# A change to a kernel

A Trainium2 kernel in Tile for eight cores. Each change is traced through the code before it is run; then its result is given, and at the end why.

## The reference

~~~python
import numpy as np
import jax
import jax.numpy as jnp
def _softmax(x, axis=-1):
    return jax.nn.softmax(x, axis=axis)
def _gelu(x):
    return jax.nn.gelu(x, approximate=True)
def _silu(x):
    return jax.nn.silu(x)
def _sigmoid(x):
    return jax.nn.sigmoid(x)
def _layernorm(x, axis=-1, eps=1e-05):
    m = jnp.mean(x, axis=axis, keepdims=True)
    v = jnp.var(x, axis=axis, keepdims=True)
    return (x - m) / jnp.sqrt(v + eps)
def _scatter_add(tgt, idx, src, axis=0):
    return tgt.at[idx].add(src)
def _segment_sum(src, seg, n):
    return jax.ops.segment_sum(src, seg, n)
kernel_name = 'mk_seq_preln_d1_jaxref_r4_a3904e'
def setup_float32(seed: int=0):
    np.random.seed(seed)
    _w = jnp.asarray
    def _L0_attn_setup():
        import jax, jax.numpy as jnp
        from jax import lax
        import numpy as np
        B, S, D = (4, 512, 256)
        D_INNER, D_STATE, D_CONV = (512, 16, 4)
        def silu(v):
            return v * jax.nn.sigmoid(v)
        key = jax.random.key(0)
        ks = jax.random.split(key, 7)
        return {'x': jax.random.normal(ks[0], (B, S, D), jnp.float32), 'w_in': jax.random.normal(ks[1], (D, 2 * D_INNER), jnp.float32) * 0.02, 'conv_w': jax.random.normal(ks[2], (D_INNER, 1, D_CONV), jnp.float32) * 0.1, 'conv_b': jax.random.normal(ks[3], (D_INNER,), jnp.float32) * 0.01, 'w_B': jax.random.normal(ks[4], (D_INNER, D_STATE), jnp.float32) * 0.02, 'w_C': jax.random.normal(ks[5], (D_STATE, D_INNER), jnp.float32) * 0.02, 'w_out': jax.random.normal(ks[6], (D_INNER, D), jnp.float32) * 0.02}
    _L0_attn_in = _L0_attn_setup()
    def _L0_ffn_setup():
        import jax, jax.numpy as jnp
        import numpy as np
        TOP_K = 2
        key = jax.random.key(0)
        ks = jax.random.split(key, 6)
        B, S, D, E = (8, 1024, 256, 8)
        s = 1.0 / np.sqrt(D)
        return {'x': jax.random.normal(ks[0], (B, S, D), dtype=jnp.float32), 'Wr': jax.random.normal(ks[1], (D, E), dtype=jnp.float32) * s, 'br': jnp.zeros((E,), dtype=jnp.float32), 'W1': jax.random.normal(ks[2], (E, D, D), dtype=jnp.float32) * s, 'b1': jnp.zeros((E, D), dtype=jnp.float32), 'W2': jax.random.normal(ks[3], (E, D, D), dtype=jnp.float32) * s, 'b2': jnp.zeros((E, D), dtype=jnp.float32)}
    _L0_ffn_in = _L0_ffn_setup()
    _d = {'L0_attn_x': _L0_attn_in['x'], 'L0_attn_w_in': _L0_attn_in['w_in'], 'L0_attn_conv_w': _L0_attn_in['conv_w'], 'L0_attn_conv_b': _L0_attn_in['conv_b'], 'L0_attn_w_B': _L0_attn_in['w_B'], 'L0_attn_w_C': _L0_attn_in['w_C'], 'L0_attn_w_out': _L0_attn_in['w_out'], 'L0_ffn_Wr': _L0_ffn_in['Wr'], 'L0_ffn_br': _L0_ffn_in['br'], 'L0_ffn_W1': _L0_ffn_in['W1'], 'L0_ffn_b1': _L0_ffn_in['b1'], 'L0_ffn_W2': _L0_ffn_in['W2'], 'L0_ffn_b2': _L0_ffn_in['b2']}
    _x0 = _d['L0_attn_x']
    _d['L0_attn_x'] = jax.random.normal(jax.random.fold_in(jax.random.key(0), 1), (8, 1024, 256), dtype=_x0.dtype)
    del _x0
    return _d
def reference_float32(L0_attn_x, L0_attn_w_in, L0_attn_conv_w, L0_attn_conv_b, L0_attn_w_B, L0_attn_w_C, L0_attn_w_out, L0_ffn_Wr, L0_ffn_br, L0_ffn_W1, L0_ffn_b1, L0_ffn_W2, L0_ffn_b2):
    def _L0_attn_ref(x, w_in, conv_w, conv_b, w_B, w_C, w_out):
        import jax, jax.numpy as jnp
        from jax import lax
        import numpy as np
        B, S, D = (4, 512, 256)
        D_INNER, D_STATE, D_CONV = (512, 16, 4)
        def silu(v):
            return v * jax.nn.sigmoid(v)
        d_inner = conv_w.shape[0]
        d_conv = conv_w.shape[2]
        xz = x @ w_in
        xp, z = jnp.split(xz, 2, axis=-1)
        xc = lax.conv_general_dilated(xp.transpose(0, 2, 1), conv_w, window_strides=(1,), padding=[(d_conv - 1, 0)], dimension_numbers=('NCH', 'OIH', 'NCH'), feature_group_count=d_inner)
        xc = (xc + conv_b[None, :, None]).transpose(0, 2, 1)
        xc = silu(xc)
        h0 = jnp.zeros((xc.shape[0], w_B.shape[1]), xc.dtype)
        def step(h, xt):
            h = h * 0.9 + 0.1 * (xt @ w_B)
            return (h, h @ w_C)
        _, ys = lax.scan(step, h0, xc.transpose(1, 0, 2))
        y = ys.transpose(1, 0, 2) * silu(z)
        return y @ w_out
    def _L0_ffn_ref(x, Wr, br, W1, b1, W2, b2):
        import jax, jax.numpy as jnp
        import numpy as np
        TOP_K = 2
        k = TOP_K
        scores0 = x[:, 0, :] @ Wr + br
        _, idx = jax.lax.top_k(scores0, k)
        W1g, b1g = (W1[idx], b1[idx])
        W2g, b2g = (W2[idx], b2[idx])
        h = jnp.einsum('bsd,bkde->bkse', x, W1g) + b1g[:, :, None, :]
        h = jax.nn.gelu(h, approximate=False)
        o = jnp.einsum('bkse,bkef->bksf', h, W2g) + b2g[:, :, None, :]
        return jnp.sum(o, axis=1) / k
    x = L0_attn_x
    x = x + _L0_attn_ref(_layernorm(x, axis=-1), L0_attn_w_in, L0_attn_conv_w, L0_attn_conv_b, L0_attn_w_B, L0_attn_w_C, L0_attn_w_out)
    x = x + _L0_ffn_ref(_layernorm(x, axis=-1), L0_ffn_Wr, L0_ffn_br, L0_ffn_W1, L0_ffn_b1, L0_ffn_W2, L0_ffn_b2)
    return x
_drawn_inputs = setup_float32
def setup_float32(seed=0):
    import zlib
    import numpy as np
    out = dict(_drawn_inputs(seed))
    spreads = {'L0_ffn_br': (0.0, 0.1), 'L0_ffn_b1': (0.0, 0.8), 'L0_ffn_b2': (0.0, 2.0)}
    factors = {'L0_attn_w_in': 8.0,
     'L0_attn_conv_w': 8.0,
     'L0_attn_conv_b': 8.0,
     'L0_attn_w_B': 8.0,
     'L0_attn_w_C': 8.0,
     'L0_attn_w_out': 8.0,
     'L0_ffn_Wr': 3.65,
     'L0_ffn_W1': 3.131,
     'L0_ffn_W2': 2.772}
    for name, (base, spread) in spreads.items():
        noise = np.random.default_rng([zlib.crc32(name.encode()), seed]).standard_normal(out[name].shape)
        drawn = base * np.exp(spread * noise) if base else spread * noise
        out[name] = jnp.asarray(drawn.astype(out[name].dtype))
    for name, factor in factors.items():
        out[name] = (out[name] * factor).astype(out[name].dtype)
    return out
def setup_inputs():
    return {k: jnp.asarray(v).astype(jnp.bfloat16) for k, v in setup_float32(0).items()}
def reference(**inputs):
    out = reference_float32(**{k: v.astype(jnp.float32) for k, v in inputs.items()})
    return jax.tree.map(lambda v: v.astype(jnp.bfloat16), out)
~~~

## The kernel

This version passes the check below.

~~~python
import numpy as np
import concourse.bass as bass
from concourse import mybir
from concourse.libnrt import (
    PhysicalAddress,
    get_dma_mask_from_physical,
    logical_to_physical_core_id,
)
F32 = mybir.dt.float32
BF = mybir.dt.bfloat16
U32 = mybir.dt.uint32
ALU = mybir.AluOpType
ACT = mybir.ActivationFunctionType
ENG = mybir.EngineType
S, D, DI, NS, NE = 1024, 256, 512, 16, 8
EPS = 1e-5
def input_shard_spec():
    return {"L0_attn_x": (("core_a", "core_b", "hbm"), None, None)}
def kernel(tc, ins, outs):
    nc = tc.nc
    x, w_in = ins["L0_attn_x"], ins["L0_attn_w_in"]
    conv_w, conv_b = ins["L0_attn_conv_w"], ins["L0_attn_conv_b"]
    w_B, w_C, w_out = ins["L0_attn_w_B"], ins["L0_attn_w_C"], ins["L0_attn_w_out"]
    Wr, br = ins["L0_ffn_Wr"], ins["L0_ffn_br"]
    W1, b1, W2, b2 = (ins["L0_ffn_" + n] for n in ("W1", "b1", "W2", "b2"))
    out = outs[0]
    ident_d = nc.inline_tensor(
        np.concatenate([np.eye(128), np.tile(np.eye(32), (4, 1))], axis=1).astype(np.float32),
        name="ident_tbl",
    )
    with (
        tc.tile_pool(name="const", bufs=1) as cp,
        tc.tile_pool(name="work", bufs=1) as wp,
        tc.tile_pool(name="small", bufs=2) as sp,
        tc.tile_pool(name="ps", bufs=8, space=bass.MemoryType.PSUM) as pp,
    ):
        def psum(dt=F32, n=512):
            return pp.tile([128, n], dt, name="ps", tag="ps")
        xs = [cp.tile([128, 2, D], BF, name=f"x{g}") for g in range(4)]
        xv = x[0].rearrange("(g p j) d -> g p j d", g=4, p=128)
        wi = cp.tile([128, 2, 2 * DI], BF, name="wi")
        wiv = w_in.rearrange("(k p) n -> p k n", p=128)
        nc.sync.dma_start(out=xs[0][:], in_=xv[0])
        nc.scalar.dma_start(out=xs[1][:], in_=xv[1])
        nc.sync.dma_start(out=wi[:, :, 0:DI], in_=wiv[:, :, 0:DI])
        nc.scalar.dma_start(out=wi[:, :, DI:], in_=wiv[:, :, DI:])
        nc.sync.dma_start(out=xs[2][:], in_=xv[2])
        nc.sync.dma_start(out=xs[3][:], in_=xv[3])
        ident_f = cp.tile([128, 160], F32, name="ident_f")
        nc.gpsimd.dma_start(out=ident_f[:], in_=ident_d[:])
        cw = cp.tile([128, 4, 4], BF, name="cw")
        nc.gpsimd.dma_start(out=cw[:], in_=conv_w.rearrange("(m p) o k -> p m (o k)", p=128))
        cb = cp.tile([128, 4], BF, name="cb")
        wB = cp.tile([128, 4, 32], BF, name="wB")
        nc.vector.memset(wB[:], 0.0)
        for m in range(4):
            ps_ = slice(32 * m, 32 * m + 32)
            nc.gpsimd.dma_start(
                out=cb[ps_, :],
                in_=conv_b[128 * m : 128 * m + 128].rearrange("(g i) -> i g", g=4),
                allow_slow_non_contiguous=True,
            )
            nc.gpsimd.dma_start(
                out=wB[ps_, :, 0:NS],
                in_=w_B[128 * m : 128 * m + 128, :].rearrange("(g i) s -> i g s", g=4),
            )
        wC = cp.tile([128, DI], BF, name="wC")
        nc.vector.memset(wC[:], 0.0)
        for q in range(4):
            nc.sync.dma_start(out=wC[32 * q : 32 * q + NS, :], in_=w_C[:, :])
        wo = cp.tile([128, 4, D], BF, name="wo")
        nc.sync.dma_start(out=wo[:], in_=w_out.rearrange("(m p) d -> p m d", p=128))
        wr = cp.tile([128, 2, NE], BF, name="wr")
        nc.sync.dma_start(out=wr[:], in_=Wr.rearrange("(k p) e -> p k e", p=128))
        brs = cp.tile([1, NE], BF, name="brs")
        nc.sync.dma_start(out=brs[:], in_=br[None, :])
        ident = cp.tile([128, 128], BF, name="ident")
        nc.vector.tensor_copy(ident[:], ident_f[:, 0:128])
        m32 = cp.tile([128, 32], BF, name="m32")
        nc.vector.tensor_copy(m32[:], ident_f[:, 128:160])
        cwf = cp.tile([128, 4, 4], F32, name="cwf")
        nc.vector.tensor_copy(cwf[:], cw[:])
        cbf = cp.tile([128, 4], F32, name="cbf")
        nc.vector.tensor_copy(cbf[:], cb[:])
        dg = cp.tile([128, 16, 32], BF, name="dg")
        for i in range(16):
            nc.vector.tensor_scalar(
                out=dg[:, i, :], in0=m32[:], scalar1=cwf[:, i // 4, i % 4 : i % 4 + 1],
                scalar2=None, op0=ALU.mult,
            )
        nhalf = cp.tile([128, 2], F32, name="nhalf")
        nc.vector.memset(nhalf[:], -0.5)
        decay = cp.tile([128, 512], F32, name="decay")
        nc.vector.memset(decay[:], 0.9)
        xnT = wp.tile([128, 2, S], BF, name="xnT")
        x1nT = wp.tile([128, 2, S], BF, name="x1nT")
        xpT = wp.tile([128, 4, S + 3], BF, name="xpT")
        nc.vector.memset(xpT[:, :, 0:3], 0.0)
        h = [wp.tile([128, 512], BF, name=f"h{i}") for i in range(2)]
        x1 = [wp.tile([128, 2, D], BF, name=f"x1_{g}") for g in range(4)]
        x1b = [wp.tile([128, 2, D], BF, name=f"x1b_{g}") for g in range(4)]
        w1s = wp.tile([128, 2, 2, D], BF, name="w1s")
        w2s = wp.tile([128, 2, 2, D], BF, name="w2s")
        b1s = wp.tile([128, 2, 2], BF, name="b1s")
        b2s = wp.tile([128, 2, D], BF, name="b2s")
        b2h = wp.tile([128, D], F32, name="b2h")
        mine = [wp.tile([128, 2, D], BF, name=f"mine{g}") for g in range(4)]
        recv = [wp.tile([128, 8, 2 * D], BF, name=f"recv{g}") for g in range(4)]
        def layernorm_T(src, dst, g):
            st = sp.tile([128, 2, 6], F32, name="st")
            mv = sp.tile([128, 2, 2], F32, name="mv")
            for j in range(2):
                nc.vector.bn_stats(out=st[:, j, :], in_=src[:, j, :])
            for j in range(2):
                nc.vector.bn_aggr(out=mv[:, j, :], in_=st[:, j, :])
            ve = sp.tile([128, 2], F32, name="ve")
            nc.vector.tensor_scalar(out=ve[:], in0=mv[:, :, 1], scalar1=EPS, scalar2=None, op0=ALU.add)
            rs = sp.tile([128, 2], F32, name="rs")
            nc.gpsimd.tensor_tensor(out=rs[:], in0=ve[:], in1=nhalf[:], op=ALU.pow)
            xn = sp.tile([128, 2, D], BF, name="xn")
            for j in range(2):
                nc.vector.tensor_scalar(
                    out=xn[:, j, :], in0=src[:, j, :], scalar1=mv[:, j, 0:1],
                    scalar2=rs[:, j : j + 1], op0=ALU.subtract, op1=ALU.mult,
                )
            pt = psum(BF, 1024)
            ptv = pt[:, 0:512].rearrange("p (k j c) -> p k j c", k=2, j=2)
            for j in range(2):
                for k in range(2):
                    nc.tensor.transpose(ptv[:, k, j, :], xn[:, j, 128 * k : 128 * k + 128], ident[:])
            for k in range(2):
                nc.vector.tensor_copy(
                    dst[:, k, 256 * g : 256 * g + 256].rearrange("p (c j) -> p c j", j=2),
                    ptv[:, k].rearrange("p j c -> p c j"),
                )
        def stage1(hf):
            for g in (2 * hf, 2 * hf + 1):
                layernorm_T(xs[g], xnT, g)
            t0 = 512 * hf
            sz = sp.tile([128, 4, 512], BF, name="sz")
            for m in range(4):
                ps = psum()
                for k in range(2):
                    nc.tensor.matmul(ps[:], wi[:, k, 128 * m : 128 * m + 128],
                                     xnT[:, k, t0 : t0 + 512], start=k == 0, stop=k == 1)
                nc.vector.tensor_copy(xpT[:, m, 3 + t0 : 3 + t0 + 512], ps[:])
            for m in range(4):
                ps = psum()
                for k in range(2):
                    nc.tensor.matmul(ps[:], wi[:, k, DI + 128 * m : DI + 128 * m + 128],
                                     xnT[:, k, t0 : t0 + 512], start=k == 0, stop=k == 1)
                nc.scalar.activation(sz[:, m, :], ps[:], ACT.Silu)
            cps = [psum() for _ in range(4)]
            for kk in range(4):
                for g in range(4):
                    for m in range(4):
                        r = slice(32 * g, 32 * g + 32)
                        nc.tensor.matmul(
                            cps[g][32 * m : 32 * m + 32, :], dg[r, 4 * m + kk, :],
                            xpT[r, m, t0 + kk : t0 + kk + 512], start=kk == 0, stop=kk == 3,
                        )
            xc = sp.tile([128, 4, 512], BF, name="xc")
            for g in range(4):
                nc.scalar.activation(xc[:, g, :], cps[g][:], ACT.Silu, bias=cbf[:, g : g + 1])
            ups = psum()
            for g in range(4):
                nc.tensor.matmul(ups[32 * g : 32 * g + 32, :], wB[:, g, :], xc[:, g, :], start=True, stop=True)
            nc.vector.tensor_tensor_scan(
                out=h[hf][:], data0=decay[:], data1=ups[:],
                initial=0.0 if hf == 0 else h[0][:, 511:512], op0=ALU.mult, op1=ALU.add,
            )
            yT = sp.tile([128, 4, 512], BF, name="yT")
            for m in range(4):
                ps = psum()
                nc.tensor.matmul(ps[:], wC[:, 128 * m : 128 * m + 128], h[hf][:], start=True, stop=True)
                nc.vector.scalar_tensor_tensor(
                    out=yT[:, m, :], in0=ps[:], scalar=0.1, in1=sz[:, m, :], op0=ALU.mult, op1=ALU.mult
                )
            for g in (2 * hf, 2 * hf + 1):
                ps = psum()
                for j in range(2):
                    for m in range(4):
                        yv = yT[:, m, 256 * (g % 2) : 256 * (g % 2) + 256].rearrange("p (c j) -> p j c", j=2)
                        nc.tensor.matmul(ps[:, 256 * j : 256 * j + 256], yv[:, j, :], wo[:, m, :],
                                         start=m == 0, stop=m == 3)
                nc.vector.tensor_tensor(
                    out=x1[g][:].rearrange("p j d -> p (j d)"), in0=ps[:],
                    in1=xs[g][:].rearrange("p j d -> p (j d)"), op=ALU.add,
                )
                layernorm_T(x1[g], x1nT, g)
        def route():
            ps = psum()
            for k in range(2):
                nc.tensor.matmul(ps[0:1, 0:NE], x1nT[:, k, 0:1], wr[:, k, :], start=k == 0, stop=k == 1)
            sc = sp.tile([1, NE], F32, name="sc")
            nc.vector.tensor_tensor(out=sc[:], in0=ps[0:1, 0:NE], in1=brs[:], op=ALU.add)
            mx = sp.tile([1, 8], F32, name="mx")
            ix = sp.tile([1, 8], U32, name="ix")
            nc.vector.max_with_indices(mx[:], ix[:], sc[:])
            for e in range(2):
                r = nc.sync.value_load(ix[0:1, e : e + 1], min_val=0, max_val=NE - 1)
                nc.sync.dma_start(out=w1s[:, e], in_=W1[bass.ds(r, 1)].rearrange("o (k p) n -> p (o k) n", p=128))
                nc.sync.dma_start(out=b1s[:, e], in_=b1[bass.ds(r, 1)].rearrange("o (m p) -> p (o m)", p=128),
                                  allow_slow_non_contiguous=True)
            for e in range(2):
                r = nc.gpsimd.value_load(ix[0:1, e : e + 1], min_val=0, max_val=NE - 1)
                nc.gpsimd.dma_start(out=w2s[:, e], in_=W2[bass.ds(r, 1)].rearrange("o (k p) n -> p (o k) n", p=128))
                nc.gpsimd.dma_start(out=b2s[:, e], in_=b2[bass.ds(r, 1)].to_broadcast([128, D]))
            nc.vector.tensor_tensor(out=b2h[:], in0=b2s[:, 0], in1=b2s[:, 1], op=ALU.add)
            nc.vector.tensor_scalar(out=b2h[:], in0=b2h[:], scalar1=0.5, scalar2=None, op0=ALU.mult)
        def stage2(hf, tcc):
            t0 = 512 * hf
            hT = sp.tile([128, 2, 2, 512], BF, name="hT")
            b1f = sp.tile([128, 2, 2], F32, name="b1f")
            nc.vector.tensor_copy(b1f[:], b1s[:])
            for e in range(2):
                for m in range(2):
                    ps = psum()
                    for k in range(2):
                        nc.tensor.matmul(ps[:], w1s[:, e, k, 128 * m : 128 * m + 128],
                                         x1nT[:, k, t0 : t0 + 512], start=k == 0, stop=k == 1)
                    nc.scalar.activation(hT[:, e, m, :], ps[:], ACT.Gelu, bias=b1f[:, e, m : m + 1])
            for g in (2 * hf, 2 * hf + 1):
                for j in range(2):
                    nc.gpsimd.tensor_tensor(out=x1b[g][:, j, :], in0=x1[g][:, j, :], in1=b2h[:], op=ALU.add)
                ps = psum()
                for j in range(2):
                    for e in range(2):
                        for k in range(2):
                            hv = hT[:, e, k, 256 * (g % 2) : 256 * (g % 2) + 256].rearrange("p (c j) -> p j c", j=2)
                            nc.tensor.matmul(ps[:, 256 * j : 256 * j + 256], hv[:, j, :], w2s[:, e, k, :],
                                             start=(e, k) == (0, 0), stop=(e, k) == (1, 1))
                nc.vector.scalar_tensor_tensor(
                    out=mine[g][:].rearrange("p j d -> p (j d)"), in0=ps[:], scalar=0.5,
                    in1=x1b[g][:].rearrange("p j d -> p (j d)"), op0=ALU.mult, op1=ALU.add,
                )
                send(g, tcc)
        ov = out.rearrange("b (g p j) d -> g p b (j d)", g=4, p=128)
        def send(g, tcc):
            mv_ = mine[g][:].rearrange("p j d -> p (j d)")
            for arm in tc.SwitchCoreId([ENG.Pool, ENG.SP], n=128):
                rank = arm.logical % 8
                root = logical_to_physical_core_id(arm.logical - rank, arm.node_id_4)
                pa = PhysicalAddress.from_phys(root, node_id=arm.pa.node_id)
                if rank:
                    tcc.remote_dma(
                        recv[g][:, rank, :], mv_, remote_sem=tcc.sems[g],
                        pid=pa.pnc, routing_id=pa.rid,
                        dma_engine_mask=get_dma_mask_from_physical(arm.pa.phys, root),
                    )
                else:
                    tcc.wait_entry_barrier(synchronizes=[])
                    total = 0
                    for r in range(1, 8):
                        src = logical_to_physical_core_id(arm.logical + r, arm.node_id_4)
                        total += get_dma_mask_from_physical(src, root).bit_count()
                    tcc.wait_inc(tcc.sems[g], total, acquire=[recv[g][:]])
                    nc.sync.dma_start(out=ov[g][:, 0, :], in_=mv_)
                    nc.sync.dma_start(out=ov[g][:, 1:8, :], in_=recv[g][:, 1:8, :])
        stage1(0)
        route()
        stage1(1)
        with tc.collective(replica_groups=[list(range(8))], shared_outs=[r[:] for r in recv], sems=4) as tcc:
            stage2(0, tcc)
            stage2(1, tcc)
~~~

## The check

Each version is built for the chip and then run in the instruction-level simulator with its race detector on. The run must end, and the outputs must be finite and agree with the reference within bounds. A version can fail by a data race, a semaphore race, a deadlock, NaN or inf, wrong values, a read of memory that it has not written, or a refusal by the build. The simulator fills memory that was never written with NaN and refuses most reads of bytes that still belong to an earlier tile. Tile gives a tile its slot at its first write; tiles of one tag take their slots in the order in which the code first writes them, while other ready work may be reordered; a deadlock over slots is found when the kernel is built.

## Change 1, to the kernel above

~~~diff
--- before.py
+++ after.py
@@ -1,4 +1,3 @@
-import numpy as np
 import concourse.bass as bass
 from concourse import mybir
 from concourse.libnrt import (
@@ -6,14 +5,19 @@
     get_dma_mask_from_physical,
     logical_to_physical_core_id,
 )
+from concourse.masks import make_identity
 F32 = mybir.dt.float32
+I32 = mybir.dt.int32
 BF = mybir.dt.bfloat16
 U32 = mybir.dt.uint32
 ALU = mybir.AluOpType
 ACT = mybir.ActivationFunctionType
+AX = mybir.AxisListType
 ENG = mybir.EngineType
 S, D, DI, NS, NE = 1024, 256, 512, 16, 8
 EPS = 1e-5
+RSQRT_SEED = 0x5F3759DF
+CHUNKS = [(0, 1), (2, 3)]
 def input_shard_spec():
     return {"L0_attn_x": (("core_a", "core_b", "hbm"), None, None)}
 def kernel(tc, ins, outs):
@@ -24,174 +28,234 @@
     Wr, br = ins["L0_ffn_Wr"], ins["L0_ffn_br"]
     W1, b1, W2, b2 = (ins["L0_ffn_" + n] for n in ("W1", "b1", "W2", "b2"))
     out = outs[0]
-    ident_d = nc.inline_tensor(
-        np.concatenate([np.eye(128), np.tile(np.eye(32), (4, 1))], axis=1).astype(np.float32),
-        name="ident_tbl",
-    )
+    chunk_of = {g: c for c, gs in enumerate(CHUNKS) for g in gs}
+    NC = len(CHUNKS)
+    width = [256 * len(gs) for gs in CHUNKS]
     with (
         tc.tile_pool(name="const", bufs=1) as cp,
-        tc.tile_pool(name="work", bufs=1) as wp,
-        tc.tile_pool(name="small", bufs=2) as sp,
+        tc.tile_pool(name="small", bufs=4) as sp,
         tc.tile_pool(name="ps", bufs=8, space=bass.MemoryType.PSUM) as pp,
     ):
         def psum(dt=F32, n=512):
             return pp.tile([128, n], dt, name="ps", tag="ps")
-        xs = [cp.tile([128, 2, D], BF, name=f"x{g}") for g in range(4)]
+        def ctile(shape, dt, name):
+            return cp.tile(shape, dt, name=name)
+        recv = [ctile([128, 8, 2 * D], BF, f"recv{g}") for g in range(4)]
+        xs = [ctile([128, 2, D], BF, f"x{g}") for g in range(4)]
+        wi = [ctile([128, 2, DI], BF, f"wi{i}") for i in range(2)]
+        cw = ctile([128, 4, 4], BF, "cw")
+        cb16 = ctile([16, 32], BF, "cb16")
+        wB = ctile([128, 4, 32], BF, "wB")
+        wC = ctile([128, DI], BF, "wC")
+        wo = ctile([128, 4, D], BF, "wo")
+        wr = ctile([128, 2, NE], BF, "wr")
+        brs = ctile([1, NE], BF, "brs")
+        ident = ctile([128, 128], BF, "ident")
+        m32 = ctile([128, 32], BF, "m32")
+        cbf = ctile([128, 4], F32, "cbf")
+        dg = ctile([128, 16, 32], BF, "dg")
+        nhalf = ctile([128, 2], F32, "nhalf")
+        decay = ctile([128, 512], F32, "decay")
+        warm = ctile([128, 512], BF, "warm")
+        ones = ctile([128, 128], BF, "ones")
+        xnT = [ctile([128, 2, w], BF, f"xnT{c}") for c, w in enumerate(width)]
+        x1nT = [ctile([128, 2, w], BF, f"x1nT{c}") for c, w in enumerate(width)]
+        xpT = [[ctile([128, w + 3], BF, f"xpT{c}_{m}") for m in range(4)] for c, w in enumerate(width)]
+        sz = [[ctile([128, w], BF, f"sz{c}_{m}") for m in range(4)] for c, w in enumerate(width)]
+        xc = [[ctile([128, w], BF, f"xc{c}_{m}") for m in range(4)] for c, w in enumerate(width)]
+        yT = [[ctile([128, 256], BF, f"yT{g}_{m}") for m in range(4)] for g in range(4)]
+        hT = [[ctile([128, w], BF, f"hT{c}_{i}") for i in range(4)] for c, w in enumerate(width)]
+        h = [ctile([128, w], BF, f"h{c}") for c, w in enumerate(width)]
+        x1 = [ctile([128, 2, D], BF, f"x1_{g}") for g in range(4)]
+        mine = [ctile([128, 2, D], BF, f"mine{g}") for g in range(4)]
+        w1s = [ctile([128, 2, D], BF, f"w1s{e}") for e in range(2)]
+        w2s = [ctile([128, 2, D], BF, f"w2s{e}") for e in range(2)]
+        b12 = ctile([128, 2 * D], BF, "b12")
+        b1f = ctile([128, 2, 2], F32, "b1f")
+        st = [ctile([128, 2, 6], F32, f"st{i}") for i in range(8)]
+        mv = [ctile([128, 2, 2], F32, f"mv{i}") for i in range(8)]
+        rs = [ctile([128, 2], F32, f"rs{i}") for i in range(8)]
+        xn = [ctile([128, 2, D], BF, f"xn{i}") for i in range(8)]
+        cps, sbank, ups = {}, {}, {}
         xv = x[0].rearrange("(g p j) d -> g p j d", g=4, p=128)
-        wi = cp.tile([128, 2, 2 * DI], BF, name="wi")
         wiv = w_in.rearrange("(k p) n -> p k n", p=128)
-        nc.sync.dma_start(out=xs[0][:], in_=xv[0])
-        nc.scalar.dma_start(out=xs[1][:], in_=xv[1])
-        nc.sync.dma_start(out=wi[:, :, 0:DI], in_=wiv[:, :, 0:DI])
-        nc.scalar.dma_start(out=wi[:, :, DI:], in_=wiv[:, :, DI:])
-        nc.sync.dma_start(out=xs[2][:], in_=xv[2])
-        nc.sync.dma_start(out=xs[3][:], in_=xv[3])
-        ident_f = cp.tile([128, 160], F32, name="ident_f")
-        nc.gpsimd.dma_start(out=ident_f[:], in_=ident_d[:])
-        cw = cp.tile([128, 4, 4], BF, name="cw")
-        nc.gpsimd.dma_start(out=cw[:], in_=conv_w.rearrange("(m p) o k -> p m (o k)", p=128))
-        cb = cp.tile([128, 4], BF, name="cb")
-        wB = cp.tile([128, 4, 32], BF, name="wB")
-        nc.vector.memset(wB[:], 0.0)
-        for m in range(4):
-            ps_ = slice(32 * m, 32 * m + 32)
-            nc.gpsimd.dma_start(
-                out=cb[ps_, :],
-                in_=conv_b[128 * m : 128 * m + 128].rearrange("(g i) -> i g", g=4),
-                allow_slow_non_contiguous=True,
+        def loads():
+            nc.sync.dma_start(out=xs[0][:], in_=xv[0])
+            nc.scalar.dma_start(out=xs[1][:], in_=xv[1])
+            nc.sync.dma_start(out=wi[0][:], in_=wiv[:, :, 0:DI])
+            nc.scalar.dma_start(out=wi[1][:], in_=wiv[:, :, DI:])
+            nc.sync.dma_start(out=cw[:], in_=conv_w.rearrange("(m p) o k -> p m (o k)", p=128))
+            nc.sync.dma_start(out=xs[2][:], in_=xv[2])
+            nc.sync.dma_start(out=xs[3][:], in_=xv[3])
+            nc.sync.dma_start(out=cb16[:], in_=conv_b.rearrange("(r i) -> r i", i=32))
+            for m in range(4):
+                nc.sync.dma_start(
+                    out=wB[32 * m : 32 * m + 32, :, 0:NS],
+                    in_=w_B[128 * m : 128 * m + 128, :].rearrange("(g i) s -> i g s", g=4),
+                )
+            for q in range(4):
+                nc.sync.dma_start(out=wC[32 * q : 32 * q + NS, :], in_=w_C[:, :])
+            nc.sync.dma_start(out=wo[:], in_=w_out.rearrange("(m p) d -> p m d", p=128))
+            nc.sync.dma_start(out=wr[:], in_=Wr.rearrange("(k p) e -> p k e", p=128))
+            nc.sync.dma_start(out=brs[:], in_=br[None, :])
+        def setup():
+            nc.vector.memset(warm[:], 0.0)
+            nc.vector.memset(wB[:], 0.0)
+            nc.vector.memset(nhalf[:], -0.5)
+            nc.vector.memset(wC[:], 0.0)
+            nc.vector.memset(decay[:], 0.9)
+            nc.vector.memset(ones[:], 1.0)
+            nc.vector.memset(b12[:], 0.0)
+            make_identity(nc, ident[:])
+            for m in range(4):
+                nc.vector.memset(xpT[0][m][:, 0:3], 0.0)
+            with nc.allow_low_precision("0/1 mask"):
+                nc.vector.tensor_reduce(
+                    out=m32[:], in_=ident[:].rearrange("p (q c) -> p c q", q=4), axis=AX.X, op=ALU.add
+                )
+        def warmup(n):
+            ps = psum()
+            for _ in range(n):
+                nc.tensor.matmul(ps[:], warm[:, 0:128], warm[:], start=True, stop=True)
+        def diag():
+            nc.gpsimd.tensor_tensor(
+                out=dg[:], in0=m32[:].unsqueeze(1).to_broadcast([128, 16, 32]),
+                in1=cw[:].rearrange("p m k -> p (m k)").unsqueeze(2).to_broadcast([128, 16, 32]),
+                op=ALU.mult,
             )
-            nc.gpsimd.dma_start(
-                out=wB[ps_, :, 0:NS],
-                in_=w_B[128 * m : 128 * m + 128, :].rearrange("(g i) s -> i g s", g=4),
-            )
-        wC = cp.tile([128, DI], BF, name="wC")
-        nc.vector.memset(wC[:], 0.0)
-        for q in range(4):
-            nc.sync.dma_start(out=wC[32 * q : 32 * q + NS, :], in_=w_C[:, :])
-        wo = cp.tile([128, 4, D], BF, name="wo")
-        nc.sync.dma_start(out=wo[:], in_=w_out.rearrange("(m p) d -> p m d", p=128))
-        wr = cp.tile([128, 2, NE], BF, name="wr")
-        nc.sync.dma_start(out=wr[:], in_=Wr.rearrange("(k p) e -> p k e", p=128))
-        brs = cp.tile([1, NE], BF, name="brs")
-        nc.sync.dma_start(out=brs[:], in_=br[None, :])
-        ident = cp.tile([128, 128], BF, name="ident")
-        nc.vector.tensor_copy(ident[:], ident_f[:, 0:128])
-        m32 = cp.tile([128, 32], BF, name="m32")
-        nc.vector.tensor_copy(m32[:], ident_f[:, 128:160])
-        cwf = cp.tile([128, 4, 4], F32, name="cwf")
-        nc.vector.tensor_copy(cwf[:], cw[:])
-        cbf = cp.tile([128, 4], F32, name="cbf")
-        nc.vector.tensor_copy(cbf[:], cb[:])
-        dg = cp.tile([128, 16, 32], BF, name="dg")
-        for i in range(16):
-            nc.vector.tensor_scalar(
-                out=dg[:, i, :], in0=m32[:], scalar1=cwf[:, i // 4, i % 4 : i % 4 + 1],
-                scalar2=None, op0=ALU.mult,
-            )
-        nhalf = cp.tile([128, 2], F32, name="nhalf")
-        nc.vector.memset(nhalf[:], -0.5)
-        decay = cp.tile([128, 512], F32, name="decay")
-        nc.vector.memset(decay[:], 0.9)
-        xnT = wp.tile([128, 2, S], BF, name="xnT")
-        x1nT = wp.tile([128, 2, S], BF, name="x1nT")
-        xpT = wp.tile([128, 4, S + 3], BF, name="xpT")
-        nc.vector.memset(xpT[:, :, 0:3], 0.0)
-        h = [wp.tile([128, 512], BF, name=f"h{i}") for i in range(2)]
-        x1 = [wp.tile([128, 2, D], BF, name=f"x1_{g}") for g in range(4)]
-        x1b = [wp.tile([128, 2, D], BF, name=f"x1b_{g}") for g in range(4)]
-        w1s = wp.tile([128, 2, 2, D], BF, name="w1s")
-        w2s = wp.tile([128, 2, 2, D], BF, name="w2s")
-        b1s = wp.tile([128, 2, 2], BF, name="b1s")
-        b2s = wp.tile([128, 2, D], BF, name="b2s")
-        b2h = wp.tile([128, D], F32, name="b2h")
-        mine = [wp.tile([128, 2, D], BF, name=f"mine{g}") for g in range(4)]
-        recv = [wp.tile([128, 8, 2 * D], BF, name=f"recv{g}") for g in range(4)]
-        def layernorm_T(src, dst, g):
-            st = sp.tile([128, 2, 6], F32, name="st")
-            mv = sp.tile([128, 2, 2], F32, name="mv")
-            for j in range(2):
-                nc.vector.bn_stats(out=st[:, j, :], in_=src[:, j, :])
-            for j in range(2):
-                nc.vector.bn_aggr(out=mv[:, j, :], in_=st[:, j, :])
+        def conv_bias():
+            ps = psum()
+            for m in range(4):
+                nc.tensor.matmul(ps[32 * m : 32 * m + 32, 0:4], cb16[:, :], ident[0:16, 4 * m : 4 * m + 4],
+                                 start=True, stop=True)
+            nc.vector.tensor_copy(cbf[:], ps[:, 0:4])
+        def ln_stats(src, i):
+            for j in range(2):
+                nc.vector.bn_stats(out=st[i][:, j, :], in_=src[:, j, :])
+            for j in range(2):
+                nc.vector.bn_aggr(out=mv[i][:, j, :], in_=st[i][:, j, :])
+        def rstd_pool(i):
             ve = sp.tile([128, 2], F32, name="ve")
-            nc.vector.tensor_scalar(out=ve[:], in0=mv[:, :, 1], scalar1=EPS, scalar2=None, op0=ALU.add)
-            rs = sp.tile([128, 2], F32, name="rs")
-            nc.gpsimd.tensor_tensor(out=rs[:], in0=ve[:], in1=nhalf[:], op=ALU.pow)
-            xn = sp.tile([128, 2, D], BF, name="xn")
+            nc.vector.tensor_scalar(out=ve[:], in0=mv[i][:, :, 1], scalar1=EPS, scalar2=None, op0=ALU.add)
+            nc.gpsimd.tensor_tensor(out=rs[i][:], in0=ve[:], in1=nhalf[:], op=ALU.pow)
+        def rstd_newton(i):
+            ve = sp.tile([128, 2], F32, name="ve")
+            t = sp.tile([128, 2], F32, name="nt")
+            y = rs[i]
+            nc.vector.tensor_scalar(out=ve[:], in0=mv[i][:, :, 1], scalar1=EPS, scalar2=None, op0=ALU.add)
+            nc.vector.tensor_scalar(out=t[:].bitcast(I32), in0=ve[:].bitcast(I32), scalar1=1, scalar2=None,
+                                    op0=ALU.logical_shift_right)
+            nc.vector.tensor_scalar(out=y[:].bitcast(I32), in0=t[:].bitcast(I32), scalar1=-1,
+                                    scalar2=RSQRT_SEED, op0=ALU.mult, op1=ALU.add)
+            for _ in range(3):
+                nc.vector.scalar_tensor_tensor(out=t[:], in0=y[:], scalar=-0.5, in1=y[:], op0=ALU.mult, op1=ALU.mult)
+                nc.vector.tensor_tensor(out=t[:], in0=t[:], in1=ve[:], op=ALU.mult)
+                nc.vector.scalar_tensor_tensor(out=y[:], in0=t[:], scalar=1.5, in1=y[:], op0=ALU.add, op1=ALU.mult)
+        def ln_apply(src, i):
             for j in range(2):
                 nc.vector.tensor_scalar(
-                    out=xn[:, j, :], in0=src[:, j, :], scalar1=mv[:, j, 0:1],
-                    scalar2=rs[:, j : j + 1], op0=ALU.subtract, op1=ALU.mult,
-                )
-            pt = psum(BF, 1024)
-            ptv = pt[:, 0:512].rearrange("p (k j c) -> p k j c", k=2, j=2)
-            for j in range(2):
-                for k in range(2):
-                    nc.tensor.transpose(ptv[:, k, j, :], xn[:, j, 128 * k : 128 * k + 128], ident[:])
+                    out=xn[i][:, j, :], in0=src[:, j, :], scalar1=mv[i][:, j, 0:1],
+                    scalar2=rs[i][:, j : j + 1], op0=ALU.subtract, op1=ALU.mult,
+                )
+        def ln_apply_pool(src, i):
+            nmr = sp.tile([128, 2], F32, name="nmr")
+            nc.vector.scalar_tensor_tensor(out=nmr[:], in0=mv[i][:, :, 0], scalar=-1.0, in1=rs[i][:],
+                                           op0=ALU.mult, op1=ALU.mult)
+            for j in range(2):
+                nc.gpsimd.tensor_scalar(
+                    out=xn[i][:, j, :], in0=src[:, j, :], scalar1=rs[i][:, j : j + 1],
+                    scalar2=nmr[:, j : j + 1], op0=ALU.mult, op1=ALU.add,
+                )
+        def transposes(dst, g, i, engines):
+            off = 256 * CHUNKS[chunk_of[g]].index(g)
             for k in range(2):
-                nc.vector.tensor_copy(
-                    dst[:, k, 256 * g : 256 * g + 256].rearrange("p (c j) -> p c j", j=2),
-                    ptv[:, k].rearrange("p j c -> p c j"),
-                )
-        def stage1(hf):
-            for g in (2 * hf, 2 * hf + 1):
-                layernorm_T(xs[g], xnT, g)
-            t0 = 512 * hf
-            sz = sp.tile([128, 4, 512], BF, name="sz")
+                pt = psum(BF, 1024)
+                for j in range(2):
+                    nc.tensor.transpose(pt[:, 128 * j : 128 * j + 128], xn[i][:, j, 128 * k : 128 * k + 128], ident[:])
+                d_ = dst[chunk_of[g]][:, k, off : off + 256].rearrange("p (c j) -> p c j", j=2)
+                s_ = pt[:, 0:256].rearrange("p (j c) -> p c j", j=2)
+                if engines[k] == "v":
+                    nc.vector.tensor_copy(d_, s_)
+                else:
+                    nc.scalar.copy(d_, s_)
+        def xp(c, engines):
+            w = width[c]
             for m in range(4):
                 ps = psum()
                 for k in range(2):
-                    nc.tensor.matmul(ps[:], wi[:, k, 128 * m : 128 * m + 128],
-                                     xnT[:, k, t0 : t0 + 512], start=k == 0, stop=k == 1)
-                nc.vector.tensor_copy(xpT[:, m, 3 + t0 : 3 + t0 + 512], ps[:])
+                    nc.tensor.matmul(ps[:, 0:w], wi[0][:, k, 128 * m : 128 * m + 128], xnT[c][:, k, :],
+                                     start=k == 0, stop=k == 1)
+                if c:
+                    nc.gpsimd.tensor_copy(xpT[c][m][:, 0:3], xpT[c - 1][m][:, width[c - 1] : width[c - 1] + 3])
+                if engines[m] == "v":
+                    nc.vector.tensor_copy(xpT[c][m][:, 3 : 3 + w], ps[:, 0:w])
+                else:
+                    nc.scalar.copy(xpT[c][m][:, 3 : 3 + w], ps[:, 0:w])
+        def zz(c):
+            w = width[c]
             for m in range(4):
                 ps = psum()
                 for k in range(2):
-                    nc.tensor.matmul(ps[:], wi[:, k, DI + 128 * m : DI + 128 * m + 128],
-                                     xnT[:, k, t0 : t0 + 512], start=k == 0, stop=k == 1)
-                nc.scalar.activation(sz[:, m, :], ps[:], ACT.Silu)
-            cps = [psum() for _ in range(4)]
+                    nc.tensor.matmul(ps[:, 0:w], wi[1][:, k, 128 * m : 128 * m + 128], xnT[c][:, k, :],
+                                     start=k == 0, stop=k == 1)
+                nc.scalar.activation(sz[c][m][:], ps[:, 0:w], ACT.Silu)
+        def conv(c):
+            w = width[c]
+            cps[c] = [psum() for _ in range(4)]
             for kk in range(4):
                 for g in range(4):
                     for m in range(4):
                         r = slice(32 * g, 32 * g + 32)
                         nc.tensor.matmul(
-                            cps[g][32 * m : 32 * m + 32, :], dg[r, 4 * m + kk, :],
-                            xpT[r, m, t0 + kk : t0 + kk + 512], start=kk == 0, stop=kk == 3,
+                            cps[c][g][32 * m : 32 * m + 32, 0:w], dg[r, 4 * m + kk, :],
+                            xpT[c][m][r, kk : kk + w], start=kk == 0, stop=kk == 3,
                         )
-            xc = sp.tile([128, 4, 512], BF, name="xc")
+        def xc_silu(c):
+            w = width[c]
             for g in range(4):
-                nc.scalar.activation(xc[:, g, :], cps[g][:], ACT.Silu, bias=cbf[:, g : g + 1])
-            ups = psum()
+                nc.scalar.activation(xc[c][g][:], cps[c][g][:, 0:w], ACT.Silu, bias=cbf[:, g : g + 1])
+        def bmm(c):
+            w = width[c]
+            ups[c] = psum()
             for g in range(4):
-                nc.tensor.matmul(ups[32 * g : 32 * g + 32, :], wB[:, g, :], xc[:, g, :], start=True, stop=True)
+                nc.tensor.matmul(ups[c][32 * g : 32 * g + 32, 0:w], wB[:, g, :], xc[c][g][:], start=True, stop=True)
+        def scan(c):
+            w = width[c]
             nc.vector.tensor_tensor_scan(
-                out=h[hf][:], data0=decay[:], data1=ups[:],
-                initial=0.0 if hf == 0 else h[0][:, 511:512], op0=ALU.mult, op1=ALU.add,
+                out=h[c][:], data0=decay[:, 0:w], data1=ups[c][:, 0:w],
+                initial=h[c - 1][:, width[c - 1] - 1 : width[c - 1]] if c else 0.0, op0=ALU.mult, op1=ALU.add,
             )
-            yT = sp.tile([128, 4, 512], BF, name="yT")
-            for m in range(4):
-                ps = psum()
-                nc.tensor.matmul(ps[:], wC[:, 128 * m : 128 * m + 128], h[hf][:], start=True, stop=True)
+        def cmm(c):
+            w = width[c]
+            sbank[c] = [psum() for _ in range(4)]
+            for m in range(4):
+                nc.tensor.matmul(sbank[c][m][:, 0:w], wC[:, 128 * m : 128 * m + 128], h[c][:], start=True, stop=True)
+        def gate(c, g):
+            off = 256 * CHUNKS[c].index(g)
+            for m in range(4):
                 nc.vector.scalar_tensor_tensor(
-                    out=yT[:, m, :], in0=ps[:], scalar=0.1, in1=sz[:, m, :], op0=ALU.mult, op1=ALU.mult
-                )
-            for g in (2 * hf, 2 * hf + 1):
-                ps = psum()
-                for j in range(2):
-                    for m in range(4):
-                        yv = yT[:, m, 256 * (g % 2) : 256 * (g % 2) + 256].rearrange("p (c j) -> p j c", j=2)
-                        nc.tensor.matmul(ps[:, 256 * j : 256 * j + 256], yv[:, j, :], wo[:, m, :],
-                                         start=m == 0, stop=m == 3)
-                nc.vector.tensor_tensor(
-                    out=x1[g][:].rearrange("p j d -> p (j d)"), in0=ps[:],
-                    in1=xs[g][:].rearrange("p j d -> p (j d)"), op=ALU.add,
-                )
-                layernorm_T(x1[g], x1nT, g)
+                    out=yT[g][m][:], in0=sbank[c][m][:, off : off + 256], scalar=0.1,
+                    in1=sz[c][m][:, off : off + 256], op0=ALU.mult, op1=ALU.mult,
+                )
+        def outp(g):
+            ps = psum()
+            for j in range(2):
+                for m in range(4):
+                    yv = yT[g][m][:].rearrange("p (c j) -> p j c", j=2)
+                    nc.tensor.matmul(ps[:, 256 * j : 256 * j + 256], yv[:, j, :], wo[:, m, :],
+                                     start=m == 0, stop=m == 3)
+            nc.vector.tensor_tensor(
+                out=x1[g][:].rearrange("p j d -> p (j d)"), in0=ps[:],
+                in1=xs[g][:].rearrange("p j d -> p (j d)"), op=ALU.add,
+            )
+        def ln2(g):
+            ln_stats(x1[g], 4 + g)
+            rstd_newton(4 + g)
+            ln_apply(x1[g], 4 + g)
         def route():
             ps = psum()
             for k in range(2):
-                nc.tensor.matmul(ps[0:1, 0:NE], x1nT[:, k, 0:1], wr[:, k, :], start=k == 0, stop=k == 1)
+                nc.tensor.matmul(ps[0:1, 0:NE], x1nT[0][:, k, 0:1], wr[:, k, :], start=k == 0, stop=k == 1)
             sc = sp.tile([1, NE], F32, name="sc")
             nc.vector.tensor_tensor(out=sc[:], in0=ps[0:1, 0:NE], in1=brs[:], op=ALU.add)
             mx = sp.tile([1, 8], F32, name="mx")
@@ -199,67 +263,122 @@
             nc.vector.max_with_indices(mx[:], ix[:], sc[:])
             for e in range(2):
                 r = nc.sync.value_load(ix[0:1, e : e + 1], min_val=0, max_val=NE - 1)
-                nc.sync.dma_start(out=w1s[:, e], in_=W1[bass.ds(r, 1)].rearrange("o (k p) n -> p (o k) n", p=128))
-                nc.sync.dma_start(out=b1s[:, e], in_=b1[bass.ds(r, 1)].rearrange("o (m p) -> p (o m)", p=128),
-                                  allow_slow_non_contiguous=True)
+                nc.sync.dma_start(out=w1s[e][:], in_=W1[bass.ds(r, 1)].rearrange("o (k p) n -> p (o k) n", p=128))
+                nc.sync.dma_start(out=b12[e : e + 1, 0:D], in_=b1[bass.ds(r, 1)])
             for e in range(2):
                 r = nc.gpsimd.value_load(ix[0:1, e : e + 1], min_val=0, max_val=NE - 1)
-                nc.gpsimd.dma_start(out=w2s[:, e], in_=W2[bass.ds(r, 1)].rearrange("o (k p) n -> p (o k) n", p=128))
-                nc.gpsimd.dma_start(out=b2s[:, e], in_=b2[bass.ds(r, 1)].to_broadcast([128, D]))
-            nc.vector.tensor_tensor(out=b2h[:], in0=b2s[:, 0], in1=b2s[:, 1], op=ALU.add)
-            nc.vector.tensor_scalar(out=b2h[:], in0=b2h[:], scalar1=0.5, scalar2=None, op0=ALU.mult)
-        def stage2(hf, tcc):
-            t0 = 512 * hf
-            hT = sp.tile([128, 2, 2, 512], BF, name="hT")
-            b1f = sp.tile([128, 2, 2], F32, name="b1f")
-            nc.vector.tensor_copy(b1f[:], b1s[:])
+                nc.gpsimd.dma_start(out=w2s[e][:], in_=W2[bass.ds(r, 1)].rearrange("o (k p) n -> p (o k) n", p=128))
+                nc.gpsimd.dma_start(out=b12[e : e + 1, D:], in_=b2[bass.ds(r, 1)])
+        def b1_bias():
+            ps = psum()
+            for m in range(2):
+                nc.tensor.matmul(ps[:, 2 * m : 2 * m + 2], b12[:, 128 * m : 128 * m + 128], ident[:, 0:2],
+                                 start=True, stop=True)
+            nc.vector.tensor_copy(b1f[:].rearrange("p m e -> p (m e)"), ps[:, 0:4])
+        def ffn1(c):
+            w = width[c]
             for e in range(2):
                 for m in range(2):
                     ps = psum()
                     for k in range(2):
-                        nc.tensor.matmul(ps[:], w1s[:, e, k, 128 * m : 128 * m + 128],
-                                         x1nT[:, k, t0 : t0 + 512], start=k == 0, stop=k == 1)
-                    nc.scalar.activation(hT[:, e, m, :], ps[:], ACT.Gelu, bias=b1f[:, e, m : m + 1])
-            for g in (2 * hf, 2 * hf + 1):
-                for j in range(2):
-                    nc.gpsimd.tensor_tensor(out=x1b[g][:, j, :], in0=x1[g][:, j, :], in1=b2h[:], op=ALU.add)
-                ps = psum()
-                for j in range(2):
-                    for e in range(2):
-                        for k in range(2):
-                            hv = hT[:, e, k, 256 * (g % 2) : 256 * (g % 2) + 256].rearrange("p (c j) -> p j c", j=2)
-                            nc.tensor.matmul(ps[:, 256 * j : 256 * j + 256], hv[:, j, :], w2s[:, e, k, :],
-                                             start=(e, k) == (0, 0), stop=(e, k) == (1, 1))
-                nc.vector.scalar_tensor_tensor(
-                    out=mine[g][:].rearrange("p j d -> p (j d)"), in0=ps[:], scalar=0.5,
-                    in1=x1b[g][:].rearrange("p j d -> p (j d)"), op0=ALU.mult, op1=ALU.add,
-                )
-                send(g, tcc)
+                        nc.tensor.matmul(ps[:, 0:w], w1s[e][:, k, 128 * m : 128 * m + 128], x1nT[c][:, k, :],
+                                         start=k == 0, stop=k == 1)
+                    nc.scalar.activation(hT[c][2 * e + m][:], ps[:, 0:w], ACT.Gelu, bias=b1f[:, m, e : e + 1])
+        def ffn2(g):
+            c = chunk_of[g]
+            off = 256 * CHUNKS[c].index(g)
+            ps = psum()
+            for j in range(2):
+                nc.tensor.matmul(ps[:, 256 * j : 256 * j + 256], ones[:], b12[:, D:], start=True, stop=False)
+                for e in range(2):
+                    for k in range(2):
+                        hv = hT[c][2 * e + k][:, off : off + 256].rearrange("p (c j) -> p j c", j=2)
+                        nc.tensor.matmul(ps[:, 256 * j : 256 * j + 256], hv[:, j, :], w2s[e][:, k, :],
+                                         start=False, stop=(e, k) == (1, 1))
+            nc.vector.scalar_tensor_tensor(
+                out=mine[g][:].rearrange("p j d -> p (j d)"), in0=ps[:], scalar=0.5,
+                in1=x1[g][:].rearrange("p j d -> p (j d)"), op0=ALU.mult, op1=ALU.add,
+            )
         ov = out.rearrange("b (g p j) d -> g p b (j d)", g=4, p=128)
-        def send(g, tcc):
-            mv_ = mine[g][:].rearrange("p j d -> p (j d)")
+        def send(gs, tcc):
             for arm in tc.SwitchCoreId([ENG.Pool, ENG.SP], n=128):
                 rank = arm.logical % 8
                 root = logical_to_physical_core_id(arm.logical - rank, arm.node_id_4)
                 pa = PhysicalAddress.from_phys(root, node_id=arm.pa.node_id)
-                if rank:
-                    tcc.remote_dma(
-                        recv[g][:, rank, :], mv_, remote_sem=tcc.sems[g],
-                        pid=pa.pnc, routing_id=pa.rid,
-                        dma_engine_mask=get_dma_mask_from_physical(arm.pa.phys, root),
-                    )
-                else:
+                if not rank:
                     tcc.wait_entry_barrier(synchronizes=[])
-                    total = 0
-                    for r in range(1, 8):
-                        src = logical_to_physical_core_id(arm.logical + r, arm.node_id_4)
-                        total += get_dma_mask_from_physical(src, root).bit_count()
-                    tcc.wait_inc(tcc.sems[g], total, acquire=[recv[g][:]])
-                    nc.sync.dma_start(out=ov[g][:, 0, :], in_=mv_)
-                    nc.sync.dma_start(out=ov[g][:, 1:8, :], in_=recv[g][:, 1:8, :])
-        stage1(0)
-        route()
-        stage1(1)
+                for g in gs:
+                    mv_ = mine[g][:].rearrange("p j d -> p (j d)")
+                    if rank:
+                        tcc.remote_dma(
+                            recv[g][:, rank, :], mv_, remote_sem=tcc.sems[g],
+                            pid=pa.pnc, routing_id=pa.rid,
+                            dma_engine_mask=get_dma_mask_from_physical(arm.pa.phys, root),
+                        )
+                    else:
+                        total = 0
+                        for r in range(1, 8):
+                            src = logical_to_physical_core_id(arm.logical + r, arm.node_id_4)
+                            total += get_dma_mask_from_physical(src, root).bit_count()
+                        tcc.wait_inc(tcc.sems[g], total, acquire=[recv[g][:]])
+                        nc.sync.dma_start(out=ov[g][:, 0, :], in_=mv_)
+                        nc.sync.dma_start(out=ov[g][:, 1:8, :], in_=recv[g][:, 1:8, :])
         with tc.collective(replica_groups=[list(range(8))], shared_outs=[r[:] for r in recv], sems=4) as tcc:
-            stage2(0, tcc)
-            stage2(1, tcc)
+            with tc.manual_schedule(engines={ENG.PE, ENG.DVE, ENG.Activation, ENG.Pool, ENG.SP}):
+                setup()
+                loads()
+                warmup(10)
+                for g in (0, 1):
+                    ln_stats(xs[g], g)
+                    rstd_pool(g)
+                for g in (0, 1):
+                    ln_apply(xs[g], g)
+                    transposes(xnT, g, g, "va")
+                diag()
+                conv_bias()
+                xp(0, "avav")
+                for g in (2, 3):
+                    ln_stats(xs[g], g)
+                    rstd_pool(g)
+                zz(0)
+                for g in (2, 3):
+                    ln_apply_pool(xs[g], g)
+                conv(0)
+                for g in (2, 3):
+                    transposes(xnT, g, g, "vv")
+                xc_silu(0)
+                xp(1, "vvvv")
+                bmm(0)
+                scan(0)
+                zz(1)
+                cmm(0)
+                gate(0, 0)
+                gate(0, 1)
+                conv(1)
+                outp(0)
+                ln2(0)
+                outp(1)
+                transposes(x1nT, 0, 4, "vv")
+                route()
+                xc_silu(1)
+                bmm(1)
+                scan(1)
+                ln2(1)
+                transposes(x1nT, 1, 5, "vv")
+                cmm(1)
+                gate(1, 2)
+                gate(1, 3)
+                b1_bias()
+                ffn1(0)
+                outp(2)
+                ln2(2)
+                ffn2(0)
+                outp(3)
+                ffn2(1)
+                transposes(x1nT, 2, 6, "va")
+                ln2(3)
+                transposes(x1nT, 3, 7, "va")
+                ffn1(1)
+                ffn2(2)
+                ffn2(3)
+                send((0, 1, 2, 3), tcc)
~~~

### Trace

1. The hunks in order.
 - Imports: `make_identity`, `I32`, `AX`, the seed and `CHUNKS` arrive; numpy and the inline table go.
 - Allocation: `recv` and nearly all buffers become single `const` tiles, split per chunk, group or m. Pool `small` has 4 slots per tag; tag `ps` keeps 8 banks.
 - Loads: `cb16` replaces `cb`, and the loads of `cw` and `wB` move to SP.
 - Setup, `warmup`, `diag` and `conv_bias` are new.
 - LayerNorm splits into stats, a Pool or a Newton rstd, a DVE or a Pool apply, and transposes of two per bank.
 - Mixer: per-chunk `xpT`, with a Pool copy of 3 carried columns; `sbank` holds four banks.
 - Route and FFN: `b12` carries both biases; `b1_bias` and a ones-matmul apply them.
 - `send` covers four groups with one entry barrier.
 - Everything is inside the collective and a `manual_schedule` over five engines.

2. Who writes the constants? `make_identity(nc, ident[:])` writes all 128 columns. `m32` sums `ident` viewed `p c q` over q, so `m32[p,c]` is 1 exactly where p mod 32 = c, as the old table had. `diag` yields `dg[p,4m+kk,c] = m32[p,c]*cw[p,m,kk]`; the old loop's `i // 4, i % 4` gives the same index. Pool reads SBUF only there.

3. Is the bias permutation right? `cb16[r,i] = conv_b[32r+i]`. For m=0 the product is `cb16.T @ ident[0:16,0:4]`, giving out[i,g] = conv_b[32g+i]; for m=3, columns 12..15 give conv_b[384+32g+i]. The old load put conv_b[128m+32g+i] at partition 32m+i. They match, each m in its own quadrant, all from row tile 0, so the PSUM clear per bank and quadrant does not cross.

4. Are partial buffers complete before full reads? `wB`, `wC` and `b12` are memset in `setup()`, traced before the DMAs that fill parts of them. Thus columns 16..31 of `wB`, rows 16..31 of each `wC` block and rows 2..127 of `b12` are zero. SP waits on those memsets; the only DVE setup instruction that waits on another engine is the reduction, on `ident`, which does not need SP. `xpT[0][m][:,0:3]` is memset. `xpT[1][m][:,0:3]` comes from `xpT[0][m][:,512:515]`: the tile is 515 wide and those columns are tokens 509, 510, 511. The conv read ends at kk+512 = 515 for kk=3, inside the tile.

5. Does the Newton path lose its bits? The shift is a raw-bit operation and exact. The multiply by -1 and add of 0x5F3759DF go through fp32, which the Trainium skill's Vector page says is exact only below 2^24. For variance near 1 the shifted value is about 0x1FC00000, near 5.3e8, with rounding steps of 32; the sum is near 1.07e9 with steps of 64, and the seed constant rounds by at most 64. An error of some 128 in the bit pattern is about 1.5e-5 relative, far below the seed's own 3 percent. Each trip forms t = -0.5*y*y*ve and y = (t+1.5)*y. Three trips take 3e-2 to about 2e-3, 4e-6 and fp32 rounding. Values stay correct.

6. The Pool apply: `nmr = -mean*rs`, then x*rs + nmr, equal to (x-mean)*rs. Its operands `xs`, `rs`, `nmr`, `xn` are all SBUF. `ve` is first written eight times over four slots; every earlier reader comes earlier in the code.

7. Transposes: each bank takes columns 0..127 and 128..255 in bf16, an even contiguous run, and the copy reads only 0..255. Destination column is off+2c+j, token order. Group 3 has off=256 and ends at 512.

8. Does a bank cycle form? `conv(0)` holds 4 until `xc_silu(0)`; between them are four transpose banks, reaching 8 at most, and DVE frees those four. `xp(1)` then follows. `cmm(0)` holds 4; `conv(1)` takes 4 more; `outp(0)` needs one, which both gates, earlier on DVE, free. `conv(1)` is held across `outp(0)`, `outp(1)`, two transposes and the ninth tile, in `route()`. Four other banks have been read by DVE by then. Even if that ninth tile took `cps[1][0]`'s bank, PE would wait on ACT's `xc_silu(1)`, which needs only `conv(1)`, earlier on PE, and no later PE work. `cmm(1)` likewise is drained by the two gates before `b1_bias`. No cycle appears. The unread `warmup` tile has only PE accessors and holds its slot only to its last matmul.

9. Queue orders across engines. PE: `xp(1)`, `bmm(0)`, `zz(1)`, `cmm(0)`, `conv(1)`, `outp(0)`. DVE: `xp(1)` copies, `scan(0)`, gates, x1 add, `ln2(0)`. ACT: `zz(0)`, `xc_silu(0)`, `zz(1)`, `xc_silu(1)`. Each wait points to earlier code: `scan(0)` to `bmm(0)`, `cmm(0)` to `scan(0)`. Pool does `ln_apply_pool` before the carry copies, and their source copies in `xp(0)` are earlier. SP's and Pool's `value_load` wait on `ix`, which needs no later SP or Pool work.

10. FFN. `b1_bias`: out[f,e] = b1[e,128m+f] lands in column 2m+e, read as `b1f[:, m, e]`. The second `start=True` clears bits in the bank, but the first column pair is finished and keeps its data. In `ffn2` the ones-product sums b2 over rows 0 and 1, the rest zero; j=0's group stops before j=1 starts. Then 0.5*(sum) + x1 is the reference. `ffn1(0)` follows groups 0 and 1's transposes, `ffn1(1)` those of 2 and 3. `route` reads column 0 of `x1nT[0]`, after group 0's copy.

11. Does one entry barrier leave a remote write unordered? `recv` tiles are single-slot, written by no local instruction, and read only after `wait_inc(tcc.sems[g], total, acquire=...)`, one semaphore per g. The single barrier precedes all four waits on the root. Rank arms only send, so no core waits on a later act of the root apart from the entry. How the builder places the entry signal is not printed.

12. Nothing found breaks the check. The riskiest access is the bank taken by `route()` while `conv(1)` holds four; `xc_silu(1)` depending only on earlier PE work closes it. What remains is builder behaviour with a core switch inside the manual schedule. The forecast is a pass.

Verdict before the run: it passes the check (chance of passing: 80 in 100).

### Result

The version passed the check.

## Why change 1 passed

A near version gave wrong values:

~~~text
AssertionError: relative error 1.008040e+00 > 2e-2
assert 1.0080400808191592 < 0.02
~~~

From that version to this one:

~~~diff
--- before.py
+++ after.py
@@ -326,6 +326,6 @@
         with tc.collective(replica_groups=[list(range(8))], shared_outs=[r[:] for r in recv], sems=4) as tcc:
             with tc.manual_schedule(engines={ENG.PE, ENG.DVE, ENG.Activation, ENG.Pool, ENG.SP}):
+                setup()
                 loads()
-                setup()
                 warmup(10)
                 for g in (0, 1):
~~~

The change gathers the memsets into `setup()` and the DMAs into `loads()`, so the order of two calls now decides what `wB` and `wC` hold. `nc.vector.memset(wB[:], 0.0)` and `nc.vector.memset(wC[:], 0.0)` cover whole tiles. The DMAs fill only `wB[32 * m : 32 * m + 32, :, 0:NS]` and rows `32 * q : 32 * q + NS` of `wC`. In this version `setup()` is traced first, so Tile makes each DMA wait for its memset; the weights land last and the padding stays zero.

The near version differs only in that order. There Tile orders the memsets after the DMAs just as dutifully. No race arises, but both weights become zero: `bmm` yields 0, `scan` yields 0, `cmm` yields 0, the gate gives 0, and `x1` is plain `x`. The normalised state, possibly the chosen experts, and the output follow. That fits a finite failure, `relative error 1.008040e+00 > 2e-2`. `b12` is spared in both, since its DMAs come in `route()`.

The deciding rule comes from the code and Tile's dependency tracking: overlapping writes keep the traced order, so the last one traced stands. The old kernel also put each memset before its DMAs.

The trace in hindsight. Step 4 decided it: "traced before the DMAs that fill parts of them" is the order the near version reverses. Recounted: columns 512..514 of `xpT[0][m]` are tokens 509 to 511; the last conv read ends at 515; `route()` takes the ninth bank counted from `conv(1)`; the shift at variance near 1 steps by 32 and the sum by 64. Step 2 assumed what `make_identity` writes, as its body is not printed, and step 11 left the entry signal's placement open. The pass settles both for the simulator, along with the core switch inside the manual schedule that step 12 left in doubt. Nothing was run on a chip.

To carry over. Where memsets and DMAs are regrouped into separate helpers, check for each tile that is only partly loaded that its whole-tile memset is still traced before the load; dependency tracking keeps a wrong order as faithfully as a right one.
